# A change to a kernel

A Trainium2 kernel in Tile for eight cores. Each change is traced through the code before it is run; then its result is given, and at the end why.

## The inputs

From the reference program:

~~~python
kernel_name = 'mk_decoder_preln_d1_seqx_r4_0f9587'
~~~

The reference program's inputs, by name, type and shape, before any split over the cores:

~~~text
x: bfloat16 [4, 512, 512]
ctx_512: bfloat16 [4, 512, 128]
L0_attn_wq_w: bfloat16 [512, 512]
L0_attn_wq_b: bfloat16 [512]
L0_attn_wk_w: bfloat16 [512, 128]
L0_attn_wk_b: bfloat16 [128]
L0_attn_wv_w: bfloat16 [512, 128]
L0_attn_wv_b: bfloat16 [128]
L0_attn_o_w: bfloat16 [512, 512]
L0_attn_o_b: bfloat16 [512]
L0_xattn_W: bfloat16 [1, 256]
L0_xattn_b: bfloat16 [1]
L0_ffn_gate_w: bfloat16 [8, 512]
L0_ffn_w1: bfloat16 [8, 512, 704]
L0_ffn_w2: bfloat16 [8, 352, 512]
L0_ffn_sw1: bfloat16 [352, 512]
L0_ffn_sw2: bfloat16 [352, 512]
L0_ffn_sw3: bfloat16 [512, 352]
~~~

## The kernel

This version passes the check below. Parts that the changes do not touch are left out, as marked.

~~~python
import numpy as np
from concourse import bass, mybir
from concourse.libnrt import PhysicalAddress, get_dma_mask_from_physical, logical_to_physical_core_id
BF = mybir.dt.bfloat16
F32 = mybir.dt.float32
AF = mybir.ActivationFunctionType
OP = mybir.AluOpType
ET = mybir.EngineType
NP_BF = mybir.dt.np(BF)
D = 512
T = 512
I = 352
E = 8
CH = ((0, 128), (128, 128), (256, 96))
EPS = 1e-5
def input_shard_spec():
    return {
        "x": (("core_a", "core_b"), None, None),
        "ctx_512": (("core_a", "core_b"), None, None),
    }
def _tables():
    half = 16
    inv = 1.0 / 10000.0 ** (np.arange(half, dtype=np.float32) / half)
    ang = np.arange(T, dtype=np.float32)[:, None] * inv[None, :]
    cos = np.tile(np.cos(ang), (1, 2)).astype(np.float32)
    sin = np.tile(np.sin(ang), (1, 2)).astype(np.float32)
# ... lines 27 to 29 left out
    ident = np.eye(128, dtype=np.float32)
    per_half = []
    for h in range(2):
# ... lines 33 to 35 left out
        per_half.append(np.concatenate([ident, kt, qt, mask], axis=1))
    return np.stack(per_half).astype(NP_BF)
DBGL = []
LASTK = {}
class Clock:
    def __init__(self):
        self.free = {"pe": 1.9, "act": 1.6, "dve": 1.3, "pool": 0.6, "dma": 0.0, "sp": 0.3}
        self.w = {}
        self.r = {}
        self.rd = {}
        self.psum = set()
        self.prev = {}
        self.tags = {}
        self.cols = {}
    def key(self, ap):
        return ap.tensor.name
    def alloc(self, pool_name, bufs, tag, ap):
        lst = self.tags.setdefault((pool_name, tag), [])
        k = self.key(ap)
        if pool_name.startswith("ps"):
            self.psum.add(k)
        if len(lst) >= bufs:
            self.prev[k] = lst[-bufs]
        lst.append(k)
    def slot_free(self, pool_name, bufs, tag):
        lst = self.tags.get((pool_name, tag), [])
        return self.touched(lst[-bufs]) + 0.15 if len(lst) >= bufs else 0.0
    def touched(self, k):
        return max(self.w.get(k, (0.0, ""))[0], self.r.get(k, 0.0))
    def avail(self, ap, eng="pe"):
        t, e = self.w.get(self.key(ap), (0.0, eng))
        if e == eng:
            return t + (0.12 if eng == "dve" else 0.0)
        return t + 0.19
    def op(self, eng, dur, reads, writes, cols=0.0):
        st = self.free[eng]
        for ap in reads:
            st = max(st, self.avail(ap, eng))
            k = self.key(ap)
            if k in self.psum and self.rd.get(k, eng) != eng:
# ... lines 76 to 87 left out
        self.st = st
        self.free[eng] = end
# ... lines 90 to 95 left out
        return end
def _n(ap):
    n = 1
    for d in ap.shape[1:]:
        n *= d
    return n
class Eng:
    def __init__(self, clock, name, real):
        self._c, self._name, self._real = clock, name, real
    def __getattr__(self, fn):
        real = getattr(self._real, fn)
        c, eng = self._c, self._name
        def call(*args, **kw):
            aps = {}
            if args:
# ... lines 111 to 148 left out
class Pool_:
    def __init__(self, clock, name, bufs, real):
        self.c, self.name, self.bufs, self.real = clock, name, bufs, real
    def tile(self, shape, dt, name, tag=None):
        kw = {} if tag is None else {"tag": tag}
        ap = self.real.tile(shape, dt, name=name, **kw)
        self.c.alloc(self.name, self.bufs, tag or name, ap)
        return ap
class Order:
    def __init__(self, clock, filler):
        self.c = clock
        self.streams = []
        self.filler = filler
    def add(self, gen):
        s = [gen, []]
        self.streams.append(s)
        self.step(s)
        return s
    def step(self, s):
        try:
            s[1] = next(s[0]) or []
        except StopIteration:
            self.streams.remove(s)
    def ready(self, s):
        t = 0.0
        for x in s[1]:
            if callable(x):
                t = max(t, x())
            elif isinstance(x, tuple):
                t = max(t, x[0].c.slot_free(x[0].name, x[0].bufs, x[1]))
            else:
                t = max(t, self.c.avail(x))
        return t
    def run(self, until=None):
        while self.streams:
            if until is not None and until():
                return
            now = self.c.free["pe"]
            r = [(self.ready(s), s) for s in self.streams]
            pick = next((s for t, s in r if t <= now + 0.15), None)
            if pick is None:
                t, pick = min(r, key=lambda v: v[0])
                if self.filler is not None and t - now > 0.3:
                    self.filler(t - 0.15)
                self.c.free["pe"] = max(self.c.free["pe"], t)
            self.step(pick)
def kernel(tc, ins, outs):
    nc = tc.nc
    with tc.manual_schedule(engines={ET.PE, ET.Activation, ET.DVE, ET.Pool}):
        _body(tc, nc, ins, outs[0])
def _body(tc, nc, ins, out):
# ... lines 200 to 203 left out
    ck = Clock()
    pe, act, dve, gp = (Eng(ck, n, r) for n, r in (("pe", nc.tensor), ("act", nc.scalar), ("dve", nc.vector), ("pool", nc.gpsimd)))
# ... lines 206 to 213 left out
    ):
        wk, wa = Pool_(ck, "wk", 2, wk_), Pool_(ck, "wa", 8, wa_)
        psS, psM, psG = Pool_(ck, "psS", 2, psS_), Pool_(ck, "psM", 2, psM_), Pool_(ck, "psG", 2, psG_)
        psY = Pool_(ck, "psY", 1, psY_)
        Y0_, Y1_ = (psY, "yp0"), (psY, "yp1")
        S_, M_, G_ = (psS, "S"), (psM, "misc"), (psG, "gu")
        def bank(name, slot=M_, dt=F32, shape=None):
            return slot[0].tile(shape or [128, 512], dt, name=name, tag=slot[1])
        def row(ap):
            return ap.rearrange("(o f) -> o f", o=1)
        def ld(q, out, in_, slow=1.0):
# ... lines 225 to 236 left out
        xs = [sb.tile([128, D], BF, name=f"xs{j}") for j in range(4)]
        ld("sp", xs[0][:], x[0, 0:128, :])
        ld("act", xs[1][:], x[0, 128:256, :])
        htab = sb.tile([128, 128 + 256 + 128 + 64], BF, name="htab")
        ld("sp", htab[:], half_d[bass.ds(half_sp, 1), :, :].rearrange("o p f -> (o p) f"))
        ident = htab[:, 0:128]
        ktab = htab[:, 128:384].rearrange("p (j s d) -> p j s d", j=4, s=2)
        qtab = htab[:, 384:512].rearrange("p (t s d) -> p t s d", t=2, s=2)
        mask = htab[:, 512:576]
        wkv = sb.tile([128, 4, 256], BF, name="wkv")
        ld("act", wkv[:, :, 0:128], ins["L0_attn_wk_w"].rearrange("(k p) f -> p k f", p=128), 2.0)
        ld("sp", wkv[:, :, 128:256], ins["L0_attn_wv_w"].rearrange("(k p) f -> p k f", p=128), 2.0)
        brow = sb.tile([1, 768], BF, name="brow")
        orow = sb.tile([1, 512], BF, name="orow")
        wx = sb.tile([128, 2], BF, name="wx")
        xb = sb.tile([128, 1], BF, name="xb")
# ... lines 253 to 258 left out
        wq_s = sb.tile([128, 4, D], BF, name="wq_s")
# ... lines 260 to 262 left out
        ctxs = sb.tile([128, 4, 128], BF, name="ctxs")
        ld("sp", ctxs[:], ctx[0].rearrange("(j p) d -> p j d", p=128), 2.0)
        xo = sb.tile([128, 2, D], BF, name="xo")
# ... lines 266 to 269 left out
        gate = sb.tile([8, D], BF, name="gate")
        ld("sp", gate[:], ins["L0_ffn_gate_w"][:, :])
        wo_s = sb.tile([128, 4, D], BF, name="wo_s")
        ld("sp", wo_s[:], ins["L0_attn_o_w"].rearrange("(k p) f -> p k f", p=128))
        sw_raw = [sb.tile([128, 3, D], BF, name=f"sw_raw{w}") for w in range(2)]
        for w, nm in enumerate(("L0_ffn_sw1", "L0_ffn_sw2")):
            ld("sp", sw_raw[w][:, 0:2, :], ins[nm][0:256, :].rearrange("(k p) f -> p k f", p=128))
            ld("sp", sw_raw[w][0:96, 2, :], ins[nm][256:352, :])
        sw3_raw = sb.tile([128, 4, I], BF, name="sw3_raw")
# ... lines 279 to 281 left out
        for e in range(E):
            w1.append(sb.tile([128, 4, 2 * I], BF, name=f"w1_{e}"))
            w2.append(sb.tile([128, 3, D], BF, name=f"w2_{e}"))
# ... lines 285 to 287 left out
        warm = sb.tile([128, 512], BF, name="warm")
        nc.vector.memset(warm[:], 0.25)
        ones = sb.tile([1, 128], BF, name="ones")
        nc.vector.memset(ones[:], 1.0)
        mhalf = sb.tile([128, 2], F32, name="mhalf")
        nc.vector.memset(mhalf[:], -0.5)
        vaug = [sb.tile([128, 2, 4, 33], BF, name=f"vaug{t}") for t in range(2)]
        actw = sb.tile([128, 1], F32, name="actw")
        nc.scalar.activation(out=actw[:], in_=mhalf[:, 0:1], func=AF.Exp)
        P = [[sb.tile([128, 2 * t + 2, 4, 128], BF, name=f"P{t}{b}") for b in range(2)] for t in range(2)]
        every = [sb.tile([128, 8, D], BF, name=f"every{t}") for t in range(2)]
        sink = psY.tile([128, D], F32, name="sink", tag="yp1")
        for t in range(2):
            nc.vector.memset(vaug[t][:], 1.0)
        for t in range(2):
            for b in range(2):
                nc.vector.memset(P[t][b][:, 2 * t + 1, :, 0:64], 0.0)
        ck.free["dve"] = 3.1
        ck.free["act"] = 3.1
        def dummies(until):
            while ck.free["pe"] < until and ck.cols.get(int((ck.free["pe"] + 8.6) / 3.4133), 0) < 3200:
                pe.matmul(sink[:, 0:256], warm[:, 0:128], warm[:, 0:256], start=True, stop=True)
        def later(d):
            at = ck.free["pe"] + d
            return lambda: at
        def rstd_of(var_ap, dst, n):
            ve = wk.tile([128, n], F32, name="ve")
            dve.tensor_scalar(out=ve[:], in0=var_ap, scalar1=EPS, scalar2=None, op0=OP.add)
            gp.tensor_tensor(out=dst, in0=ve[:], in1=mhalf[:, 0:n], op=OP.pow)
        xnT = [sb.tile([128, 4, 128], BF, name=f"xnT{j}") for j in range(4)]
        xown = [sb.tile([128, 4, 128], BF, name=f"xown{t}") for t in range(2)]
        kT = [sb.tile([128, 2, 128], BF, name=f"kT{t}") for t in range(2)]
        qT = [sb.tile([128, 4, 128], BF, name=f"qT{t}") for t in range(2)]
        def stage_qkv(t):
            Q_ = (M_, G_)[t]
            st = sb.tile([128, 2, 6], F32, name=f"st{t}")
            mv = sb.tile([128, 2, 2], F32, name=f"mv{t}")
            xns = []
            rs = []
            for jj in range(2):
                yield [xs[2 * t + jj]]
                dve.bn_stats(out=st[:, jj, :], in_=xs[2 * t + jj][:])
                dve.bn_aggr(out=mv[:, jj, :], in_=st[:, jj, :])
                rs.append(wk.tile([128, 1], F32, name=f"rs{jj}"))
                rstd_of(mv[:, jj, 1:2], rs[jj][:], 1)
            for jj in range(2):
                yield [rs[jj]]
                xn = wk.tile([128, D], BF, name="xn")
                dve.tensor_scalar(out=xn[:], in0=xs[2 * t + jj][:], scalar1=mv[:, jj, 0:1], scalar2=rs[jj][:],
                                  op0=OP.subtract, op1=OP.mult)
                xns.append(xn)
            for jj in range(2):
                yield [xns[jj], htab, Q_]
                tp = bank("tp", Q_, BF, [128, 4, 128])
                for k in range(4):
                    pe.transpose(tp[:, k, :], xns[jj][:, k * 128:(k + 1) * 128], ident)
                act.copy(out=xnT[2 * t + jj][:], in_=tp[:])
                dve.tensor_copy(out=xown[t][:, :, jj * 64:(jj + 1) * 64],
                                in_=xnT[2 * t + jj][:].rearrange("p k (h r) -> p k h r", h=2)[:, :, bass.ds(half_dv, 1), :].rearrange("p k h r -> p k (h r)"))
            yield [xnT[2 * t], wkv, brow, Q_]
            kvp = bank("kvp", Q_)
            for jj in range(2):
                yield [xnT[2 * t + jj]]
                for k in range(4):
                    pe.matmul(kvp[:, jj * 256:(jj + 1) * 256], xnT[2 * t + jj][:, k, :], wkv[:, k, :], start=(k == 0), stop=False)
                pe.matmul(kvp[:, jj * 256:(jj + 1) * 256], ones[:], brow[:, 512:768], start=False, stop=True)
            kv4 = kvp[:].rearrange("p (j s f) -> p j s f", j=2, s=2)
            kc = wk.tile([128, 2, 4, 32], BF, name="kc")
            ks = wk.tile([128, 2, 4, 32], BF, name="ks")
            kr = wk.tile([128, 2, 4, 32], BF, name="kr")
            kin = kv4[:, :, 0, :].rearrange("p j (g d) -> p j g d", g=4)
            kt_ = ktab[:, 2 * t:2 * t + 2]
            dve.tensor_tensor(out=kc[:], in0=kin, in1=kt_[:, :, 0:1, :].broadcast_to([128, 2, 4, 32]), op=OP.mult)
            for s_ in range(2):
                dve.tensor_tensor(out=ks[:, :, :, s_ * 16:(s_ + 1) * 16], in0=kin[:, :, :, (1 - s_) * 16:(2 - s_) * 16],
                                  in1=kt_[:, :, 1:2, s_ * 16:(s_ + 1) * 16].broadcast_to([128, 2, 4, 16]), op=OP.mult)
            act.copy(out=vaug[t][:, :, :, 0:32], in_=kv4[:, :, 1, :].rearrange("p j (g d) -> p j g d", g=4))
            dve.tensor_tensor(out=kr[:], in0=kc[:], in1=ks[:], op=OP.add)
            yield [xown[t], wq_s, Q_]
            qp = bank("qp", Q_)
            for k in range(4):
                if k == 2:
                    yield []
                pe.matmul(qp[:], xown[t][:, k, :], wq_s[:, k, :], start=(k == 0), stop=False)
            pe.matmul(qp[:], ones[:], brow[:, 0:512], start=False, stop=True)
            qc = wk.tile([128, 16, 32], BF, name="qc")
            qs = wk.tile([128, 16, 32], BF, name="qs")
            qr = wk.tile([128, 4, 4, 32], BF, name="qr")
            src = qp[:].rearrange("p (h d) -> p h d", h=16)
            dve.tensor_tensor(out=qc[:], in0=src, in1=qtab[:, t, 0:1, :].broadcast_to([128, 16, 32]), op=OP.mult)
            for s_ in range(2):
                dve.tensor_tensor(out=qs[:, :, s_ * 16:(s_ + 1) * 16], in0=src[:, :, (1 - s_) * 16:(2 - s_) * 16],
                                  in1=qtab[:, t, 1:2, s_ * 16:(s_ + 1) * 16].broadcast_to([128, 16, 16]), op=OP.mult)
            dve.tensor_tensor(out=qr[:].rearrange("p c g d -> p g c d"), in0=qc[:].rearrange("p (g c) d -> p g c d", g=4),
                              in1=qs[:].rearrange("p (g c) d -> p g c d", g=4), op=OP.add)
            yield [kr, Q_]
            tk = bank("tk", Q_, BF, [128, 6, 128])
            for jj in range(2):
                pe.transpose(tk[:, jj, :], kr[:, jj].rearrange("p g d -> p (g d)"), ident)
            act.copy(out=kT[t][:], in_=tk[:, 0:2, :])
            yield [qr]
            for c in range(4):
                pe.transpose(tk[:, 2 + c, :], qr[:, c].rearrange("p g d -> p (g d)"), ident)
            dve.tensor_copy(out=qT[t][:], in_=tk[:, 2:6, :])
        scale = 1.0 / float(np.sqrt(np.float32(32)))
        attn = [sb.tile([128, D], BF, name=f"attn{t}") for t in range(2)]
        def stage_attn(t):
            nkb = 2 * t + 2
            mb = mask[:, None, :].broadcast_to([128, 4, 64])
            def pv_of(g):
                Pg = P[t][g % 2]
                pv = bank("pv")
                for c in range(4):
                    for kb in range(nkb):
                        pe.matmul(pv[:, c * 33:(c + 1) * 33], Pg[:, kb, c, :], vaug[kb // 2][:, kb % 2, g, :],
                                  start=(kb == 0), stop=(kb == nkb - 1))
                pv3 = pv[:, 0:132].rearrange("p (c d) -> p c d", c=4)
                rc = wk.tile([128, 4, 1], F32, name="rc")
                dve.reciprocal(out=rc[:], in_=pv3[:, :, 32:33])
                dve.tensor_tensor(out=attn[t][:, g * 128:(g + 1) * 128].rearrange("p (c d) -> p c d", c=4),
                                  in0=pv3[:, :, 0:32], in1=rc[:].broadcast_to([128, 4, 32]), op=OP.mult)
            for g in range(4):
                gp_ = slice(32 * g, 32 * g + 32)
                Pg = P[t][g % 2]
                for kb in range(nkb):
                    yield [kT[kb // 2], qT[t], S_]
                    S = psS.tile([128, 4, 128], F32, name="S", tag="S")
                    diag = kb - 2 * t
                    lo_q = 64 if diag == 1 else 0
                    pe.matmul(S[:, :, lo_q:128], kT[kb // 2][gp_, kb % 2, :], qT[t][gp_, :, lo_q:128], start=True, stop=(diag < 0))
                    if diag >= 0:
                        pe.matmul(S[:, :, diag * 64:diag * 64 + 64], ident, mb, start=False, stop=True)
                    act.activation(out=Pg[:, kb, :, lo_q:128], in_=S[:, :, lo_q:128], func=AF.Exp, scale=scale)
                    if kb == 1 and g > 0:
                        yield [P[t][(g - 1) % 2], M_]
                        pv_of(g - 1)
            yield [P[t][1], M_]
            pv_of(3)
        t2 = [sb.tile([128, D], BF, name=f"t2_{t}") for t in range(2)]
        ctxT = sb.tile([128, 4, 2, 64], BF, name="ctxT")
        gateT = sb.tile([128, 4, 8], BF, name="gateT")
        def stage_sig():
            yield [ctxs, Y0_]
            tp = bank("tpc", Y0_, BF, [128, 4, 128])
            for j in range(4):
                pe.transpose(tp[:, j, :], ctxs[:, j, :], ident)
            act.copy(out=ctxT[:].rearrange("p j h r -> p j (h r)"), in_=tp[:])
            cto = sb.tile([128, 4, 64], BF, name="cto")
            dve.tensor_copy(out=cto[:], in_=ctxT[:, :, bass.ds(half_dv, 1), :].rearrange("p j h r -> p j (h r)"))
            yield [gate, Y0_]
            tg = bank("tg", Y0_, BF, [128, 4, 8])
            for k in range(4):
                pe.transpose(tg[:, k, :], gate[:, k * 128:(k + 1) * 128], ident[0:8, 0:8])
            act.copy(out=gateT[:], in_=tg[:])
            yield [cto, Y0_, wx, xb]
            si = bank("si", Y0_)
            for t in range(2):
                pe.matmul(si[:, t:t + 1], cto[:, 2 * t:2 * t + 2, :].rearrange("p j r -> p (j r)"), wx[:, 0:1], start=True, stop=True)
            bias = sb.tile([128, 2], F32, name="sgb")
            dve.tensor_scalar(out=bias[:], in0=si[:, 0:2], scalar1=xb[:], scalar2=0.5, op0=OP.add, op1=OP.mult)
            yield [Y0_]
            sj = bank("sj", Y0_)
            pe.matmul(sj[:], wx[:, 1:2].broadcast_to([128, 128]), ctxT[:].rearrange("p j h r -> p (j h r)"), start=True, stop=True)
            for t in range(2):
                yield [bias, sj]
                act.activation(out=t2[t][:], in_=sj[:], func=AF.Tanh, bias=bias[:, t:t + 1], scale=0.5)
                gp.tensor_scalar(out=t2[t][:], in0=t2[t][:], scalar1=0.3, scalar2=0.3, op0=OP.mult, op1=OP.add)
        sw1T = sb.tile([128, 4, 2 * I], BF, name="sw1T")
        sw3T = sb.tile([128, 3, D], BF, name="sw3T")
        state = {}
        def idle():
            return min(ck.free["dve"], ck.free["act"]) - 0.2
        def stage_shared_w():
            def evac(**kw):
                if ck.free["dve"] < ck.free["act"]:
                    dve.tensor_copy(**kw)
                else:
                    act.copy(**kw)
            for w in range(2):
                for i, (o, n) in enumerate(CH):
                    yield [sw_raw[w], Y0_, idle]
                    tp = bank("tps", Y0_, BF, [128, 4, 128])
                    for k in range(4):
                        pe.transpose(tp[:, k, 0:n], sw_raw[w][0:n, i, k * 128:(k + 1) * 128], ident[0:n, 0:n])
                    evac(out=sw1T[:, :, w * I + o:w * I + o + n], in_=tp[:, :, 0:n])
            for i, (o, n) in enumerate(CH):
                yield [sw3_raw, Y0_, idle]
                tp = bank("tps3", Y0_, BF, [128, 4, 128])
                for k in range(4):
                    pe.transpose(tp[0:n, k, :], sw3_raw[:, k, o:o + n], ident)
                evac(out=sw3T[0:n, i, :].rearrange("p (k h) -> p k h", k=4), in_=tp[0:n])
            state["shared"] = True
        x2 = [sb.tile([128, D], F32, name=f"x2_{t}") for t in range(2)]
        cc2 = [sb.tile([128, 1], F32, name=f"cc2_{t}") for t in range(2)]
        hT = [sb.tile([128, 4, 128], BF, name=f"hT{t}") for t in range(2)]
        cwb = [sb.tile([128, E, 128], BF, name=f"cwb{t}") for t in range(2)]
        def stage_mid(t):
            yield [xo, M_, orow]
            op = bank("op")
            pe.matmul(op[:], ident, xo[:, t, :], start=True, stop=False)
            pe.matmul(op[:], ones[:], orow[:], start=False, stop=False)
            yield [attn[t], M_]
            tp = bank("tpa", M_, BF, [128, 4, 128])
            for k in range(4):
                pe.transpose(tp[:, k, :], attn[t][:, k * 128:(k + 1) * 128], ident)
            aT = wk.tile([128, 4, 128], BF, name="aT")
            dve.tensor_copy(out=aT[:], in_=tp[:])
            yield [aT, wo_s]
            for k in range(4):
                pe.matmul(op[:], aT[:, k, :], wo_s[:, k, :], start=False, stop=(k == 3))
            x1 = op
            yield [op]
            st = wk.tile([128, 6], F32, name="st2")
            mv = wk.tile([128, 2], F32, name="mv2")
            r = wk.tile([128, 1], F32, name="r2")
            dve.bn_stats(out=st[:], in_=x1[:])
            dve.bn_aggr(out=mv[:], in_=st[:])
            rstd_of(mv[:, 1:2], r[:], 1)
            yield [r, t2[t]]
            a = wk.tile([128, 1], F32, name="a2")
            dve.tensor_scalar(out=a[:], in0=r[:], scalar1=0.4, scalar2=1.0, op0=OP.mult, op1=OP.add)
            dve.scalar_tensor_tensor(out=x2[t][:], in0=x1[:], scalar=a[:], in1=t2[t][:], op0=OP.mult, op1=OP.add)
            st3 = wk.tile([128, 6], F32, name="st3")
            mv3 = wk.tile([128, 2], F32, name="mv3")
            r3 = wk.tile([128, 1], F32, name="r3")
            dve.bn_stats(out=st3[:], in_=x2[t][:])
            dve.bn_aggr(out=mv3[:], in_=st3[:])
            rstd_of(mv3[:, 1:2], r3[:], 1)
            dve.tensor_scalar(out=cc2[t][:], in0=r[:], scalar1=mv[:, 0:1], scalar2=-0.4, op0=OP.mult, op1=OP.mult)
            yield [r3]
            hi = wk.tile([128, D], BF, name="hi")
            dve.tensor_scalar(out=hi[:], in0=x2[t][:], scalar1=mv3[:, 0:1], scalar2=r3[:], op0=OP.subtract, op1=OP.mult)
            yield [hi, M_]
            tph = bank("tph", M_, BF, [128, 4, 128])
            for k in range(4):
                pe.transpose(tph[:, k, :], hi[:, k * 128:(k + 1) * 128], ident)
            act.copy(out=hT[t][:], in_=tph[:])
            state[f"h{t}"] = True
            lo = wk.tile([128, D], BF, name="lo")
            xf = wk.tile([128, D], F32, name="xf")
            dve.tensor_scalar(out=xf[:], in0=x2[t][:], scalar1=mv3[:, 0:1], scalar2=r3[:], op0=OP.subtract, op1=OP.mult)
            dve.tensor_tensor(out=lo[:], in0=xf[:], in1=hi[:], op=OP.subtract)
            yield [lo, M_]
            tpl = bank("tpl", M_, BF, [128, 4, 128])
            for k in range(4):
                pe.transpose(tpl[:, k, :], lo[:, k * 128:(k + 1) * 128], ident)
            loT = wk.tile([128, 4, 128], BF, name="loT")
            dve.tensor_copy(out=loT[:], in_=tpl[:])
            yield [loT, hT[t], gateT, M_]
            lg = bank("lg")
            for k in range(4):
                pe.matmul(lg[:, 0:8], hT[t][:, k, :], gateT[:, k, :], start=(k == 0), stop=False)
            for k in range(4):
                pe.matmul(lg[:, 0:8], loT[:, k, :], gateT[:, k, :], start=False, stop=(k == 3))
            yield [lg]
            mx = wk.tile([128, 8], F32, name="mx")
            dve.max(out=mx[:], in_=lg[:, 0:8])
            nmx = wk.tile([128, 1], F32, name="nmx")
            dve.tensor_scalar(out=nmx[:], in0=mx[:, 0:1], scalar1=-1.0, scalar2=None, op0=OP.mult)
            ex = wk.tile([128, 8], F32, name="ex")
            se = wk.tile([128, 1], F32, name="se")
            act.activation(out=ex[:], in_=lg[:, 0:8], func=AF.Exp, bias=nmx[:], scale=1.0, accum_out=se[:])
            yield [se]
            rse = wk.tile([128, 1], F32, name="rse")
            dve.reciprocal(out=rse[:], in_=se[:])
            sc = wk.tile([128, 8], F32, name="sc")
            dve.tensor_scalar(out=sc[:], in0=ex[:], scalar1=rse[:], scalar2=None, op0=OP.mult)
            ms = wk.tile([128, 8], F32, name="ms")
            dve.max(out=ms[:], in_=sc[:])
            den = wk.tile([128, 1], F32, name="den")
            dve.tensor_scalar(out=den[:], in0=ms[:, 0:1], scalar1=ms[:, 1:2], scalar2=1e-20, op0=OP.add, op1=OP.add)
            dve.reciprocal(out=den[:], in_=den[:])
            mk = wk.tile([128, 8], F32, name="mk")
            dve.tensor_scalar(out=mk[:], in0=sc[:], scalar1=ms[:, 1:2], scalar2=den[:], op0=OP.is_ge, op1=OP.mult)
            cw = wk.tile([128, 8], BF, name="cw")
            dve.scalar_tensor_tensor(out=cw[:], in0=sc[:], scalar=0.5, in1=mk[:], op0=OP.mult, op1=OP.mult)
            for hf in range(2):
                yield [cw, M_]
                cb = bank("cb")
                for e in range(4):
                    pe.matmul(cb[:, e * 128:(e + 1) * 128], cw[:, hf * 4 + e:hf * 4 + e + 1].broadcast_to([128, 128]), ident,
                              start=True, stop=True)
                act.copy(out=cwb[t][:, hf * 4:hf * 4 + 4, :], in_=cb[:].rearrange("p (e q) -> p e q", e=4))
            state[f"cw{t}"] = True
        def w_in(e):
            return sw1T if e == E else w1[e]
        def w_out(e):
            return sw3T if e == E else w2[e]
        oS = [sb.tile([128, D], BF, name=f"oS{t}") for t in range(2)]
        def stage_ffn(t, es):
            yp = None
            jobs = []
            for a in range(0, len(es), 2):
# ... lines 581 to 588 left out
            def scale_act(job, ac, n):
                as_ = wa.tile([128, 256], BF, name="as_")
                for s_, (e, i) in enumerate(job):
                    sl = slice(s_ * 128, (s_ + 1) * 128)
                    if e == E:
                        gp.tensor_scalar(out=as_[0:n, sl], in0=ac[0:n, sl], scalar1=0.5, scalar2=None, op0=OP.mult)
                    else:
                        gp.tensor_tensor(out=as_[0:n, sl], in0=ac[0:n, sl], in1=cwb[t][0:n, e, :], op=OP.mult)
                ready.append((job, as_, n))
            def down(job, as_, n):
                nonlocal n_down, yp
                if yp is None:
                    yp = psY.tile([128, D], F32, name=f"yacc{t}", tag=f"yp{t}")
                for s_, (e, i) in enumerate(job):
                    pe.matmul(yp[:], as_[0:n, s_ * 128:(s_ + 1) * 128], w_out(e)[0:n, i, :],
                              start=(n_down == 0), stop=(n_down == total - 1))
                    n_down += 1
            def flush():
                while unscaled and (f"cw{t}" in state or all(e == E for e, _ in unscaled[0][0])):
                    scale_act(*unscaled.pop(0))
            for job in jobs:
                while len(unscaled) >= 7:
                    yield [later(0.3)]
                    flush()
                yield [G_, hT[t]] + [w_in(e) for e, _ in job]
                gu = bank("gu", G_)
                n = CH[job[0][1]][1]
                for s_, (e, i) in enumerate(job):
                    o = CH[i][0]
                    for part in range(2):
                        if s_ + part > 0:
                            yield []
                        dst = gu[0:n, part * 256 + s_ * 128:part * 256 + (s_ + 1) * 128]
                        for k in range(4):
                            pe.matmul(dst, w_in(e)[:, k, part * I + o:part * I + o + n], hT[t][:, k, :],
                                      start=(k == 0), stop=(k == 3))
                yield [gu]
                w = 128 * len(job)
                th = wk.tile([128, 256], BF, name="th")
                act.activation(out=th[0:n, 0:w], in_=gu[0:n, 0:w], func=AF.Tanh, scale=0.5)
                sg = wk.tile([128, 256], F32, name="sg")
                dve.scalar_tensor_tensor(out=sg[0:n, 0:w], in0=th[0:n, 0:w], scalar=1.0, in1=gu[0:n, 0:w], op0=OP.add, op1=OP.mult)
                ac = wa.tile([128, 256], BF, name="ac")
                dve.tensor_tensor(out=ac[0:n, 0:w], in0=sg[0:n, 0:w], in1=gu[0:n, 256:256 + w], op=OP.mult)
                unscaled.append((job, ac, n))
                flush()
                while ready and ck.avail(ready[0][1]) <= ck.free["pe"] + 0.1 and ck.avail(w_out(ready[0][0][-1][0])) <= ck.free["pe"]:
                    yield [ready[0][1]]
                    down(*ready.pop(0))
# ... lines 638 to 667 left out
        def chain(t):
            yield from stage_qkv(t)
            if t == 1:
                yield [lambda: 0.0 if "h0" in state else 1.0e6]
            yield from stage_attn(t)
            yield from stage_mid(t)
        def clear():
            for t in range(2):
                ev = every[t][:].rearrange("p e f -> p (e f)").bitcast(F32)
                for q in range(4):
                    yield [lambda: ck.free["pool"] + 0.6]
                    gp.memset(ev[:, q * 512:(q + 1) * 512], 0.0)
            state["clear"] = True
# ... lines 681 to 697 left out
~~~

## The check

Each version is built for the chip and then run in the instruction-level simulator with its race detector on. The run must end, and the outputs must be finite and agree with the reference within bounds. A version can fail by a data race, a semaphore race, a deadlock, NaN or inf, wrong values, a read of memory that it has not written, or a refusal by the build. The simulator fills memory that was never written with NaN and refuses most reads of bytes that still belong to an earlier tile. Tile gives a tile its slot at its first write; tiles of one tag take their slots in the order in which the code first writes them, while other ready work may be reordered; a deadlock over slots is found when the kernel is built. The race detector takes semaphore waits and drains, with what follows from them, as order. Queue order serves between TensorE's matmuls and transposes, except in the row-tile case below; on another engine it does not order a compute instruction's write after an earlier compute instruction's read, whatever the distance. It also counts as data races, when nothing orders them, two engines on one PSUM bank and 32-partition quadrant, reads included; two matmuls from different row tiles of one tiling mode into one bank and quadrant; and two Pool instructions in which different Q7 cores both read or both write the same 16 partitions, the cores being counted from each operand's start partition. A wait on an engine's compute instruction covers its earlier compute instructions. Most reads of SBUF or PSUM bytes last written under another tensor's name are refused, padding included.

## Change 1, to the kernel above

~~~diff
--- before.py
+++ after.py
@@ -185,7 +185,7 @@
                 return
             now = self.c.free["pe"]
             r = [(self.ready(s), s) for s in self.streams]
-            pick = next((s for t, s in r if t <= now + 0.15), None)
+            pick = next((s for t, s in r if t <= now + 0.04), None)
             if pick is None:
                 t, pick = min(r, key=lambda v: v[0])
                 if self.filler is not None and t - now > 0.3:
@@ -307,6 +307,18 @@
         def dummies(until):
             while ck.free["pe"] < until and ck.cols.get(int((ck.free["pe"] + 8.6) / 3.4133), 0) < 3200:
                 pe.matmul(sink[:, 0:256], warm[:, 0:128], warm[:, 0:256], start=True, stop=True)
+        def evac(out, in_):
+            n = _n(out)
+            ta = max(ck.free["act"], ck.avail(in_, "act")) + n * 0.83e-3
+            td = max(ck.free["dve"], ck.avail(in_, "dve")) + n * 0.55e-3
+            if ta < td:
+                act.copy(out=out, in_=in_)
+            else:
+                dve.tensor_copy(out=out, in_=in_)
+        def DV_():
+            return ck.free["dve"] - 0.1
+        def AC_():
+            return ck.free["act"] - 0.1
         def later(d):
             at = ck.free["pe"] + d
             return lambda: at
@@ -323,46 +335,46 @@
             st = sb.tile([128, 2, 6], F32, name=f"st{t}")
             mv = sb.tile([128, 2, 2], F32, name=f"mv{t}")
             xns = []
-            rs = []
-            for jj in range(2):
-                yield [xs[2 * t + jj]]
-                dve.bn_stats(out=st[:, jj, :], in_=xs[2 * t + jj][:])
-                dve.bn_aggr(out=mv[:, jj, :], in_=st[:, jj, :])
-                rs.append(wk.tile([128, 1], F32, name=f"rs{jj}"))
-                rstd_of(mv[:, jj, 1:2], rs[jj][:], 1)
-            for jj in range(2):
-                yield [rs[jj]]
-                xn = wk.tile([128, D], BF, name="xn")
-                dve.tensor_scalar(out=xn[:], in0=xs[2 * t + jj][:], scalar1=mv[:, jj, 0:1], scalar2=rs[jj][:],
-                                  op0=OP.subtract, op1=OP.mult)
-                xns.append(xn)
+            if t == 0:
+                rs = []
+                for jj in range(2):
+                    yield [xs[jj]]
+                    dve.bn_stats(out=st[:, jj, :], in_=xs[jj][:])
+                    dve.bn_aggr(out=mv[:, jj, :], in_=st[:, jj, :])
+                    rs.append(wk.tile([128, 1], F32, name=f"rs{jj}"))
+                    rstd_of(mv[:, jj, 1:2], rs[jj][:], 1)
+                for jj in range(2):
+                    yield [rs[jj]]
+                    xn = sb.tile([128, D], BF, name=f"xn{jj}")
+                    dve.tensor_scalar(out=xn[:], in0=xs[jj][:], scalar1=mv[:, jj, 0:1], scalar2=rs[jj][:],
+                                      op0=OP.subtract, op1=OP.mult)
+                    xns.append(xn)
+            else:
+                sm, nm, ss, ve, rr, nr = (sb.tile([128, 2], F32, name=f"ln1_{q}") for q in range(6))
+                for jj in range(2):
+                    yield [xs[2 + jj], AC_]
+                    xn = sb.tile([128, D], BF, name=f"xn{2 + jj}")
+                    act.activation(out=xn[:], in_=xs[2 + jj][:], func=AF.Identity, accum_out=sm[:, jj:jj + 1])
+                    xns.append(xn)
+                gp.tensor_scalar(out=nm[:], in0=sm[:], scalar1=-1.0 / D, scalar2=None, op0=OP.mult)
+                for jj in range(2):
+                    yield [nm, AC_]
+                    act.activation(out=xns[jj][:], in_=xs[2 + jj][:], func=AF.Square, bias=nm[:, jj:jj + 1], accum_out=ss[:, jj:jj + 1])
+                gp.tensor_scalar(out=ve[:], in0=ss[:], scalar1=1.0 / D, scalar2=EPS, op0=OP.mult, op1=OP.add)
+                gp.tensor_tensor(out=rr[:], in0=ve[:], in1=mhalf[:], op=OP.pow)
+                gp.tensor_tensor(out=nr[:], in0=nm[:], in1=rr[:], op=OP.mult)
+                for jj in range(2):
+                    yield [nr, AC_]
+                    act.activation(out=xns[jj][:], in_=xs[2 + jj][:], func=AF.Identity, bias=nr[:, jj:jj + 1], scale=rr[:, jj:jj + 1])
             for jj in range(2):
                 yield [xns[jj], htab, Q_]
                 tp = bank("tp", Q_, BF, [128, 4, 128])
                 for k in range(4):
                     pe.transpose(tp[:, k, :], xns[jj][:, k * 128:(k + 1) * 128], ident)
-                act.copy(out=xnT[2 * t + jj][:], in_=tp[:])
+                evac(xnT[2 * t + jj][:], tp[:])
+                yield [xnT[2 * t + jj], DV_]
                 dve.tensor_copy(out=xown[t][:, :, jj * 64:(jj + 1) * 64],
                                 in_=xnT[2 * t + jj][:].rearrange("p k (h r) -> p k h r", h=2)[:, :, bass.ds(half_dv, 1), :].rearrange("p k h r -> p k (h r)"))
-            yield [xnT[2 * t], wkv, brow, Q_]
-            kvp = bank("kvp", Q_)
-            for jj in range(2):
-                yield [xnT[2 * t + jj]]
-                for k in range(4):
-                    pe.matmul(kvp[:, jj * 256:(jj + 1) * 256], xnT[2 * t + jj][:, k, :], wkv[:, k, :], start=(k == 0), stop=False)
-                pe.matmul(kvp[:, jj * 256:(jj + 1) * 256], ones[:], brow[:, 512:768], start=False, stop=True)
-            kv4 = kvp[:].rearrange("p (j s f) -> p j s f", j=2, s=2)
-            kc = wk.tile([128, 2, 4, 32], BF, name="kc")
-            ks = wk.tile([128, 2, 4, 32], BF, name="ks")
-            kr = wk.tile([128, 2, 4, 32], BF, name="kr")
-            kin = kv4[:, :, 0, :].rearrange("p j (g d) -> p j g d", g=4)
-            kt_ = ktab[:, 2 * t:2 * t + 2]
-            dve.tensor_tensor(out=kc[:], in0=kin, in1=kt_[:, :, 0:1, :].broadcast_to([128, 2, 4, 32]), op=OP.mult)
-            for s_ in range(2):
-                dve.tensor_tensor(out=ks[:, :, :, s_ * 16:(s_ + 1) * 16], in0=kin[:, :, :, (1 - s_) * 16:(2 - s_) * 16],
-                                  in1=kt_[:, :, 1:2, s_ * 16:(s_ + 1) * 16].broadcast_to([128, 2, 4, 16]), op=OP.mult)
-            act.copy(out=vaug[t][:, :, :, 0:32], in_=kv4[:, :, 1, :].rearrange("p j (g d) -> p j g d", g=4))
-            dve.tensor_tensor(out=kr[:], in0=kc[:], in1=ks[:], op=OP.add)
             yield [xown[t], wq_s, Q_]
             qp = bank("qp", Q_)
             for k in range(4):
@@ -370,25 +382,49 @@
                     yield []
                 pe.matmul(qp[:], xown[t][:, k, :], wq_s[:, k, :], start=(k == 0), stop=False)
             pe.matmul(qp[:], ones[:], brow[:, 0:512], start=False, stop=True)
+            yield [wkv, brow, Q_]
+            kvp = bank("kvp", Q_)
+            for jj in range(2):
+                yield []
+                for k in range(4):
+                    pe.matmul(kvp[:, jj * 256:(jj + 1) * 256], xnT[2 * t + jj][:, k, :], wkv[:, k, :], start=(k == 0), stop=False)
+                pe.matmul(kvp[:, jj * 256:(jj + 1) * 256], ones[:], brow[:, 512:768], start=False, stop=True)
             qc = wk.tile([128, 16, 32], BF, name="qc")
             qs = wk.tile([128, 16, 32], BF, name="qs")
             qr = wk.tile([128, 4, 4, 32], BF, name="qr")
             src = qp[:].rearrange("p (h d) -> p h d", h=16)
+            yield [qp, DV_]
             dve.tensor_tensor(out=qc[:], in0=src, in1=qtab[:, t, 0:1, :].broadcast_to([128, 16, 32]), op=OP.mult)
             for s_ in range(2):
+                yield [DV_]
                 dve.tensor_tensor(out=qs[:, :, s_ * 16:(s_ + 1) * 16], in0=src[:, :, (1 - s_) * 16:(2 - s_) * 16],
                                   in1=qtab[:, t, 1:2, s_ * 16:(s_ + 1) * 16].broadcast_to([128, 16, 16]), op=OP.mult)
+            yield [DV_]
             dve.tensor_tensor(out=qr[:].rearrange("p c g d -> p g c d"), in0=qc[:].rearrange("p (g c) d -> p g c d", g=4),
                               in1=qs[:].rearrange("p (g c) d -> p g c d", g=4), op=OP.add)
-            yield [kr, Q_]
+            kv4 = kvp[:].rearrange("p (j s f) -> p j s f", j=2, s=2)
+            kc = wk.tile([128, 2, 4, 32], BF, name="kc")
+            ks = wk.tile([128, 2, 4, 32], BF, name="ks")
+            kr = wk.tile([128, 2, 4, 32], BF, name="kr")
+            kin = kv4[:, :, 0, :].rearrange("p j (g d) -> p j g d", g=4)
+            kt_ = ktab[:, 2 * t:2 * t + 2]
+            yield [kvp, DV_]
+            dve.tensor_tensor(out=kc[:], in0=kin, in1=kt_[:, :, 0:1, :].broadcast_to([128, 2, 4, 32]), op=OP.mult)
+            for s_ in range(2):
+                dve.tensor_tensor(out=ks[:, :, :, s_ * 16:(s_ + 1) * 16], in0=kin[:, :, :, (1 - s_) * 16:(2 - s_) * 16],
+                                  in1=kt_[:, :, 1:2, s_ * 16:(s_ + 1) * 16].broadcast_to([128, 2, 4, 16]), op=OP.mult)
+            yield [DV_]
+            dve.tensor_tensor(out=kr[:], in0=kc[:], in1=ks[:], op=OP.add)
+            act.copy(out=vaug[t][:, :, :, 0:32], in_=kv4[:, :, 1, :].rearrange("p j (g d) -> p j g d", g=4))
+            yield [qr, Q_]
             tk = bank("tk", Q_, BF, [128, 6, 128])
+            for c in range(4):
+                pe.transpose(tk[:, 2 + c, :], qr[:, c].rearrange("p g d -> p (g d)"), ident)
+            yield [kr]
             for jj in range(2):
                 pe.transpose(tk[:, jj, :], kr[:, jj].rearrange("p g d -> p (g d)"), ident)
-            act.copy(out=kT[t][:], in_=tk[:, 0:2, :])
-            yield [qr]
-            for c in range(4):
-                pe.transpose(tk[:, 2 + c, :], qr[:, c].rearrange("p g d -> p (g d)"), ident)
             dve.tensor_copy(out=qT[t][:], in_=tk[:, 2:6, :])
+            dve.tensor_copy(out=kT[t][:], in_=tk[:, 0:2, :])
         scale = 1.0 / float(np.sqrt(np.float32(32)))
         attn = [sb.tile([128, D], BF, name=f"attn{t}") for t in range(2)]
         def stage_attn(t):
@@ -427,26 +463,26 @@
         ctxT = sb.tile([128, 4, 2, 64], BF, name="ctxT")
         gateT = sb.tile([128, 4, 8], BF, name="gateT")
         def stage_sig():
-            yield [ctxs, Y0_]
-            tp = bank("tpc", Y0_, BF, [128, 4, 128])
+            yield [ctxs, G_]
+            tp = bank("tpc", G_, BF, [128, 4, 128])
             for j in range(4):
                 pe.transpose(tp[:, j, :], ctxs[:, j, :], ident)
-            act.copy(out=ctxT[:].rearrange("p j h r -> p j (h r)"), in_=tp[:])
+            evac(ctxT[:].rearrange("p j h r -> p j (h r)"), tp[:])
             cto = sb.tile([128, 4, 64], BF, name="cto")
             dve.tensor_copy(out=cto[:], in_=ctxT[:, :, bass.ds(half_dv, 1), :].rearrange("p j h r -> p j (h r)"))
-            yield [gate, Y0_]
-            tg = bank("tg", Y0_, BF, [128, 4, 8])
+            yield [gate, G_]
+            tg = bank("tg", G_, BF, [128, 4, 8])
             for k in range(4):
                 pe.transpose(tg[:, k, :], gate[:, k * 128:(k + 1) * 128], ident[0:8, 0:8])
             act.copy(out=gateT[:], in_=tg[:])
-            yield [cto, Y0_, wx, xb]
-            si = bank("si", Y0_)
+            yield [cto, G_, wx, xb]
+            si = bank("si", G_)
             for t in range(2):
                 pe.matmul(si[:, t:t + 1], cto[:, 2 * t:2 * t + 2, :].rearrange("p j r -> p (j r)"), wx[:, 0:1], start=True, stop=True)
             bias = sb.tile([128, 2], F32, name="sgb")
             dve.tensor_scalar(out=bias[:], in0=si[:, 0:2], scalar1=xb[:], scalar2=0.5, op0=OP.add, op1=OP.mult)
-            yield [Y0_]
-            sj = bank("sj", Y0_)
+            yield [G_]
+            sj = bank("sj", G_)
             pe.matmul(sj[:], wx[:, 1:2].broadcast_to([128, 128]), ctxT[:].rearrange("p j h r -> p (j h r)"), start=True, stop=True)
             for t in range(2):
                 yield [bias, sj]
@@ -458,24 +494,19 @@
         def idle():
             return min(ck.free["dve"], ck.free["act"]) - 0.2
         def stage_shared_w():
-            def evac(**kw):
-                if ck.free["dve"] < ck.free["act"]:
-                    dve.tensor_copy(**kw)
-                else:
-                    act.copy(**kw)
             for w in range(2):
                 for i, (o, n) in enumerate(CH):
                     yield [sw_raw[w], Y0_, idle]
                     tp = bank("tps", Y0_, BF, [128, 4, 128])
                     for k in range(4):
                         pe.transpose(tp[:, k, 0:n], sw_raw[w][0:n, i, k * 128:(k + 1) * 128], ident[0:n, 0:n])
-                    evac(out=sw1T[:, :, w * I + o:w * I + o + n], in_=tp[:, :, 0:n])
+                    evac(sw1T[:, :, w * I + o:w * I + o + n], tp[:, :, 0:n])
             for i, (o, n) in enumerate(CH):
                 yield [sw3_raw, Y0_, idle]
                 tp = bank("tps3", Y0_, BF, [128, 4, 128])
                 for k in range(4):
                     pe.transpose(tp[0:n, k, :], sw3_raw[:, k, o:o + n], ident)
-                evac(out=sw3T[0:n, i, :].rearrange("p (k h) -> p k h", k=4), in_=tp[0:n])
+                evac(sw3T[0:n, i, :].rearrange("p (k h) -> p k h", k=4), tp[0:n])
             state["shared"] = True
         x2 = [sb.tile([128, D], F32, name=f"x2_{t}") for t in range(2)]
         cc2 = [sb.tile([128, 1], F32, name=f"cc2_{t}") for t in range(2)]
@@ -491,19 +522,19 @@
             for k in range(4):
                 pe.transpose(tp[:, k, :], attn[t][:, k * 128:(k + 1) * 128], ident)
             aT = wk.tile([128, 4, 128], BF, name="aT")
-            dve.tensor_copy(out=aT[:], in_=tp[:])
+            evac(aT[:], tp[:])
             yield [aT, wo_s]
             for k in range(4):
                 pe.matmul(op[:], aT[:, k, :], wo_s[:, k, :], start=False, stop=(k == 3))
             x1 = op
-            yield [op]
+            yield [op, DV_]
             st = wk.tile([128, 6], F32, name="st2")
             mv = wk.tile([128, 2], F32, name="mv2")
             r = wk.tile([128, 1], F32, name="r2")
             dve.bn_stats(out=st[:], in_=x1[:])
             dve.bn_aggr(out=mv[:], in_=st[:])
             rstd_of(mv[:, 1:2], r[:], 1)
-            yield [r, t2[t]]
+            yield [r, t2[t], DV_]
             a = wk.tile([128, 1], F32, name="a2")
             dve.tensor_scalar(out=a[:], in0=r[:], scalar1=0.4, scalar2=1.0, op0=OP.mult, op1=OP.add)
             dve.scalar_tensor_tensor(out=x2[t][:], in0=x1[:], scalar=a[:], in1=t2[t][:], op0=OP.mult, op1=OP.add)
@@ -514,32 +545,34 @@
             dve.bn_aggr(out=mv3[:], in_=st3[:])
             rstd_of(mv3[:, 1:2], r3[:], 1)
             dve.tensor_scalar(out=cc2[t][:], in0=r[:], scalar1=mv[:, 0:1], scalar2=-0.4, op0=OP.mult, op1=OP.mult)
-            yield [r3]
+            yield [r3, DV_]
             hi = wk.tile([128, D], BF, name="hi")
             dve.tensor_scalar(out=hi[:], in0=x2[t][:], scalar1=mv3[:, 0:1], scalar2=r3[:], op0=OP.subtract, op1=OP.mult)
             yield [hi, M_]
             tph = bank("tph", M_, BF, [128, 4, 128])
             for k in range(4):
                 pe.transpose(tph[:, k, :], hi[:, k * 128:(k + 1) * 128], ident)
-            act.copy(out=hT[t][:], in_=tph[:])
+            evac(hT[t][:], tph[:])
             state[f"h{t}"] = True
             lo = wk.tile([128, D], BF, name="lo")
             xf = wk.tile([128, D], F32, name="xf")
+            yield [DV_]
             dve.tensor_scalar(out=xf[:], in0=x2[t][:], scalar1=mv3[:, 0:1], scalar2=r3[:], op0=OP.subtract, op1=OP.mult)
+            yield [DV_]
             dve.tensor_tensor(out=lo[:], in0=xf[:], in1=hi[:], op=OP.subtract)
             yield [lo, M_]
             tpl = bank("tpl", M_, BF, [128, 4, 128])
             for k in range(4):
                 pe.transpose(tpl[:, k, :], lo[:, k * 128:(k + 1) * 128], ident)
             loT = wk.tile([128, 4, 128], BF, name="loT")
-            dve.tensor_copy(out=loT[:], in_=tpl[:])
+            evac(loT[:], tpl[:])
             yield [loT, hT[t], gateT, M_]
             lg = bank("lg")
             for k in range(4):
                 pe.matmul(lg[:, 0:8], hT[t][:, k, :], gateT[:, k, :], start=(k == 0), stop=False)
             for k in range(4):
                 pe.matmul(lg[:, 0:8], loT[:, k, :], gateT[:, k, :], start=False, stop=(k == 3))
-            yield [lg]
+            yield [lg, DV_]
             mx = wk.tile([128, 8], F32, name="mx")
             dve.max(out=mx[:], in_=lg[:, 0:8])
             nmx = wk.tile([128, 1], F32, name="nmx")
@@ -547,7 +580,7 @@
             ex = wk.tile([128, 8], F32, name="ex")
             se = wk.tile([128, 1], F32, name="se")
             act.activation(out=ex[:], in_=lg[:, 0:8], func=AF.Exp, bias=nmx[:], scale=1.0, accum_out=se[:])
-            yield [se]
+            yield [se, DV_]
             rse = wk.tile([128, 1], F32, name="rse")
             dve.reciprocal(out=rse[:], in_=se[:])
             sc = wk.tile([128, 8], F32, name="sc")
@@ -567,7 +600,7 @@
                 for e in range(4):
                     pe.matmul(cb[:, e * 128:(e + 1) * 128], cw[:, hf * 4 + e:hf * 4 + e + 1].broadcast_to([128, 128]), ident,
                               start=True, stop=True)
-                act.copy(out=cwb[t][:, hf * 4:hf * 4 + 4, :], in_=cb[:].rearrange("p (e q) -> p e q", e=4))
+                evac(cwb[t][:, hf * 4:hf * 4 + 4, :], cb[:].rearrange("p (e q) -> p e q", e=4))
             state[f"cw{t}"] = True
         def w_in(e):
             return sw1T if e == E else w1[e]
@@ -622,11 +655,12 @@
                         for k in range(4):
                             pe.matmul(dst, w_in(e)[:, k, part * I + o:part * I + o + n], hT[t][:, k, :],
                                       start=(k == 0), stop=(k == 3))
-                yield [gu]
+                yield [gu, AC_]
                 w = 128 * len(job)
                 th = wk.tile([128, 256], BF, name="th")
                 act.activation(out=th[0:n, 0:w], in_=gu[0:n, 0:w], func=AF.Tanh, scale=0.5)
                 sg = wk.tile([128, 256], F32, name="sg")
+                yield [th, DV_]
                 dve.scalar_tensor_tensor(out=sg[0:n, 0:w], in0=th[0:n, 0:w], scalar=1.0, in1=gu[0:n, 0:w], op0=OP.add, op1=OP.mult)
                 ac = wa.tile([128, 256], BF, name="ac")
                 dve.tensor_tensor(out=ac[0:n, 0:w], in0=sg[0:n, 0:w], in1=gu[0:n, 256:256 + w], op=OP.mult)
~~~

### Trace

**1. Hunks, in order.**
- `Order.run`: the slack for picking a ready stream drops from 0.15 to 0.04.
- New `evac`, `DV_` and `AC_`. `evac` sends a PSUM copy to ScalarE or VectorE by modelled time.
- `stage_qkv` layer norm: for t=0, `xn0`/`xn1` move to `sb`. For t=1, the statistics come from ScalarE sums with Pool arithmetic, in tiles `ln1_0..5` and `xn2`/`xn3`.
- `stage_qkv` projection: `qp` now comes before `kvp`, both in tag `Q_`. Their readers follow later, with yields between them. `tk` is filled qr first.
- `stage_sig`: `tpc`, `tg`, `si`, `sj` move from tag `yp0` (1 slot) to `gu` (2 slots).
- `stage_shared_w`: the local `evac` goes.
- `stage_mid`: `evac` replaces fixed copies, and `DV_` yields are added.
- `stage_ffn`: `AC_` and `[th, DV_]` yields.

**2. New layer norm for t=1: are its operands written and legal?** `act.activation(... func=AF.Identity, accum_out=sm[:, jj:jj + 1])` writes each column of `sm`. `nm = -sm/D` is on Pool, all in SBUF. `Square` with bias `nm` sums (x−mean)² into `ss`, and `ve = ss/D + EPS`. `rr = ve^-0.5` uses `mhalf`, [128,2] F32. `nr = nm*rr`, and the last Identity gives x·rr − mean·rr. Bias and scale are [128,1] fp32 columns, which the Trainium skill allows for ScalarE. The three writes of `xn` fall on one tile, which Tile tracks. The Pool instructions all start at partition 0, so each core keeps its own 16 partitions. The values are right.

**3. `evac` operands.** It is called with slices of PSUM tiles. ScalarE and VectorE may both read PSUM; Pool is never chosen. Outputs are bf16 in SBUF. `_n(out)` multiplies `shape[1:]`, which every passed AP has. `stage_shared_w` finds the outer name after its local one is removed. Nothing is left undefined.

**4. Space.** Four `xn` tiles of 1 KiB replace two `wk` slots of 1 KiB: about 2 KiB of growth, plus padding on six small tiles. The full total is not formed here.

**5. M_ in `stage_qkv(0)`.** tp0 and tp1 are each evacuated at once. `qp` takes slot A and `kvp` slot B. `tk` is first written after `qs` and after `kc`, `ks` and the `vaug` copy, so every reader of both is already issued. Another M_ user before `h0` would matter, but chain(1) waits at `"h0" in state` before its attention. This tag closes for t=0.

**6. G_ in `stage_qkv(1)` beside `stage_sig`.** For t=1, `Q_ = (M_, G_)[t]` is G_, and sig now asks for `yield [ctxs, G_]`. Can both slots be held by tiles whose readers are not yet issued when sig writes a third?
- chain(1) writes `qp` (slot A), then `kvp` (slot B). The code between these and the last `qs` holds `yield [qp, DV_]` and a `yield [DV_]` inside each trip `s_`.
- Before the change, `qp` was written only after the readers of `kvp` had been issued, so one slot stayed available.
- `ready` tests `slot_free`, which is `touched(lst[-bufs]) + 0.15`. With `lst[-2]` = `qp`, `touched` is `qp`'s last traced access. A reader not yet traced does not count. So the clock calls the slot free while `qs` is still to be issued.

**7. The window, by hand.** `kvp` takes two trips of four 256-column matmuls plus a bias matmul, so `touched(qp)+0.15` passes during them. After `qc` (512 PSUM elements, about half a microsecond on VectorE), `DV_` stands well above `now + 0.04` if VectorE was busy until about `now`. The chain is then not picked, and the loop offers PE to any other ready stream. The same can happen after each `qs` half. If chain(0) has VectorE busy, the window opens earlier, at `yield [qp, DV_]`.

**8. What sig does inside it.** The four transposes into `tpc` are PE's next instructions, and the tile needs a G slot. `qp` is released only after the second `qs`, and `kvp` after `ks` and `vaug`. Directly after the transposes, sig issues `evac(ctxT, tp)` and then, always, `dve.tensor_copy(out=cto[:], in_=ctxT...)`. That VectorE copy sits in the queue ahead of the remaining `qs`. VectorE waits on `ctxT`, `ctxT` on the `tpc` transposes, the transposes on `qp`'s slot, and the slot on `qs` behind `cto`. The engine lists PE, Activation, DVE and Pool are in `tc.manual_schedule`, so the order is not rearranged. This is a cycle over slots.

`si` closes the same cycle, through `dve.tensor_scalar(out=bias[:], in0=si...)`. `tg` has only a ScalarE reader and closes it only if VectorE has other work depending on it or on later PE work.

**9. Is the overlap certain?** `ctxs` is loaded just after the `wq_s` region; `gate` comes later still, after `xo`, on "sp". sig therefore spans the arrivals of `ctxs` and `gate`, with `si` after the `gate` transposes. `qp(1)` needs `wq_s` and follows the ScalarE layer norm of t=1. The two spans lie close together. The order of `add` calls, the modelled DMA times and parts of `Clock.op` are left out, so the coincidence is likely, not proven. If all of sig's G steps fall before `kvp`'s first write, no cycle forms: with `qp` alone outstanding, `tpc` uses the other slot and is released at once.

**10. FFN.** `gu` now waits through `[gu, AC_]` and `[th, DV_]`. Each stream holds one `gu`, one `th` and one `sg`. Two streams fit two slots; the number of streams is left out. `sg` is first written after its yield, in stream order. This does not fail by itself.

**11. `stage_mid`.** `xf` and `lo` are now split by yields. Each chain holds one `xf` of two, and one `hi`. `lg` may stay unread longer while chain(1) issues `pv`, but `pv_of` writes and reads its tile without a yield, so it reuses the other slot. The read of `t2[t]` needs sig's Tanh and Pool write issued earlier; `avail` returns 0 for an unwritten tile, so only timing orders this. sig has far less work than attention, so an unwritten read is unlikely.

**12. Races and banks.** All engine pairs touch tiles tracked by Tile, so waits are generated. Splitting `tk` into two VectorE copies after both transpose groups removes one cross-engine interleave. No unordered access shows.

**13. Weighing.** Values, legality and races close. The one strong fault is slot exhaustion in `gu`: `qp` and `kvp` are held unread across `DV_` yields while sig may write `tpc` or `si` with a VectorE reader ahead of `qs`. It depends on modelled times, but the windows are wide and `slot_free` cannot see them. The forecast is a slot deadlock found at the build, with a substantial chance of passing should sig land outside the window.

Verdict before the run: it deadlocks (chance of passing: 42 in 100).

### Result

The version deadlocked.

~~~text
concourse.bass_interp.DeadlockException: Deadlock detected!
Tile gu_631 (needed by I-632, InstMatmult from kernel.py::140) is waiting for a slot of tag 'gu' (without tag= or offset=, a tile's tag is its name) of pool 'psG' (bufs=2); all of that tag's slots are held by kvp_615, qp_596.
If the tiles on a line above must be live at the same time, raise bufs= for their tag or give some of them another tag.
Core 0, ins I-633, InstMatmult from kernel.py::140 deadlocked waiting for instruction I-632, InstMatmult from kernel.py::140 to start in instruction I-633
Core 0, ins I-634, InstMatmult from kernel.py::140 deadlocked waiting for instruction I-633, InstMatmult from kernel.py::140 to start in instruction I-634
Core 0, ins I-639, InstMatmult from kernel.py::140 deadlocked waiting for instruction I-635, InstMatmult from kernels/tile_own_b
~~~

## Trying a fix

Step 6 found the two holders, but step 10 cleared the tile that asks. PE instruction I-632 is the first write of gu_631, the tile of `gu = bank("gu", G_)` in `stage_ffn`; `kvp_615` and `qp_596` of `stage_qkv(1)` hold both slots. The change writes `kvp` while `qc` and `qs` are still unissued, then yields at `yield [qp, DV_]` and each `yield [DV_]`. The FFN stream steps in. Its matmuls block PE, and its `sg`, which reads `gu`, likely stands on VectorE ahead of remaining readers of `qp` and `kvp`. The message is cut before it could show that. A repair can let the chain hold only one tile with unissued readers, leaving the other slot to its neighbour. Moving `kvp` behind the readers of `qp` does so.

~~~diff
--- before.py
+++ after.py
@@ -383,11 +383,4 @@
                 pe.matmul(qp[:], xown[t][:, k, :], wq_s[:, k, :], start=(k == 0), stop=False)
             pe.matmul(qp[:], ones[:], brow[:, 0:512], start=False, stop=True)
-            yield [wkv, brow, Q_]
-            kvp = bank("kvp", Q_)
-            for jj in range(2):
-                yield []
-                for k in range(4):
-                    pe.matmul(kvp[:, jj * 256:(jj + 1) * 256], xnT[2 * t + jj][:, k, :], wkv[:, k, :], start=(k == 0), stop=False)
-                pe.matmul(kvp[:, jj * 256:(jj + 1) * 256], ones[:], brow[:, 512:768], start=False, stop=True)
             qc = wk.tile([128, 16, 32], BF, name="qc")
             qs = wk.tile([128, 16, 32], BF, name="qs")
@@ -403,4 +396,11 @@
             dve.tensor_tensor(out=qr[:].rearrange("p c g d -> p g c d"), in0=qc[:].rearrange("p (g c) d -> p g c d", g=4),
                               in1=qs[:].rearrange("p (g c) d -> p g c d", g=4), op=OP.add)
+            yield [wkv, brow, Q_]
+            kvp = bank("kvp", Q_)
+            for jj in range(2):
+                yield []
+                for k in range(4):
+                    pe.matmul(kvp[:, jj * 256:(jj + 1) * 256], xnT[2 * t + jj][:, k, :], wkv[:, k, :], start=(k == 0), stop=False)
+                pe.matmul(kvp[:, jj * 256:(jj + 1) * 256], ones[:], brow[:, 512:768], start=False, stop=True)
             kv4 = kvp[:].rearrange("p (j s f) -> p j s f", j=2, s=2)
             kc = wk.tile([128, 2, 4, 32], BF, name="kc")
~~~

Every reader of `qp` is now issued before `kvp` is written, and every reader of `kvp` before `tk`. The chain and one FFN stream then need two `gu` slots at most. No tile or byte is added, and the arithmetic stays. The risk is a third holder: `sj` also waits across yields, though `t2` should be finished before the FFN starts. Shifted modelled times may also expose a shortage in `misc` or in a `wa` tag. Chance of passing: 77 in 100.

The patched version passed the check.

The run confirms that `qp` and `kvp` held unread together were the fault: with `kvp` written behind the last `qs`, the version passes, though the patched version was not run on a chip. The patch cures it. It gives up the early issue of `kvp`'s matmuls, ahead of `qp`'s readers. That `sg` closed the cycle stays a guess resting on left-out lines. The number of FFN streams and the moment at which `sj` is written also rest on left-out lines. `sj` is read across `yield [bias, sj]` in the same tag, so `sj`, `qp` and one `gu` could still meet there under another order; the pass speaks only for the order of this build.

## Why change 1 failed

Tile gives a slot at first write and reuses it only after the old tile's accessors finish; that rule is Tile's, and the message shows it here. `slot_free` does not guard it, because `touched(lst[-bufs])` knows only accesses already traced. Before the change the same `slot_free` stood, but `kvp`'s readers were all issued before `qp` was written, and the readers of `kvp` and of `qp` each followed the tile's last matmul with no yield between.

On a chip. The build stops while the instructions are being ordered, so no program exists and nothing reaches a chip.

The trace in hindsight. The forecast was right. Steps 6 and 7 decided it: `qp` and `kvp` unread across `DV_` yields, with `slot_free` blind to untraced readers. The third tile was misnamed.

Step 8, "The four transposes into `tpc` are PE's next instructions": the tile that asks is the FFN's, not `tpc` or `si`.

Step 9, "If all of sig's G steps fall before `kvp`'s first write, no cycle forms": `gu` forms one without sig.

Step 10, "Two streams fit two slots": `qp` and `kvp` share that tag, so one FFN `gu` beside chain(1)'s two tiles makes three.

Step 9 leaned on left-out `add` calls and load times. The result settles that FFN overlaps `stage_qkv(1)` in this build; it does not show whether sig does. Step 11's doubt on `t2[t]` was not settled by the failing run; the patched version passed without a wrong value or a read of unwritten memory.

To carry over. When a change puts yields between a tile's write and its readers, or writes a second tile of a tag before the first one's readers are issued, count the tiles that every stream sharing the tag can hold open at once, and check whether the scheduler's slot test sees readers that are not yet traced.
